# A change to a kernel

A Trainium2 kernel in raw Bass. Each change is traced through the code before it is run; then its result is given, and at the end why.

## The inputs

From the reference program:

~~~python
kernel_name = 'mk_pixart_resid_d1_seqx_r8_e7ac68'
~~~

The reference program's inputs, by name, type and shape:

~~~text
x: float32 [32, 128, 128]
ctx_1024: float32 [32, 128, 128]
condB_pt: float32 [32]
_lenS2: int32 [32]
L0_xcond_W_a: float32 [128, 128]
L0_xcond_W_c: float32 [128, 256]
L0_ffn_W_gate: float32 [128, 8]
L0_ffn_W_in: float32 [8, 128, 512]
L0_ffn_b_in: float32 [8, 512]
L0_ffn_W_out: float32 [8, 512, 128]
L0_ffn_b_out: float32 [8, 128]
~~~

## The kernel

This version passes the check below. Parts that the changes do not touch are left out, as marked.

~~~python
import numpy as np
import concourse.bass as bass
from concourse import mybir
from contextlib import ExitStack
F32 = mybir.dt.float32
F32R = mybir.dt.float32r
BF16 = mybir.dt.bfloat16
I32 = mybir.dt.int32
U32 = mybir.dt.uint32
U8 = mybir.dt.uint8
ALU = mybir.AluOpType
ACT = mybir.ActivationFunctionType
AX = mybir.AxisListType.X
P = 128
NB = 32
GB = 4
NG = NB // GB
NH = 2
HB = NB // NH
HG = NG // NH
E = 8
K = 2
M = 512
MC = M // P
ST = (HB * P * K + E * (P - 1)) // P
T = NH * ST
ROW = 132
TOKEN, SECOND = P, P + 1
NROWS = NB * P * K
SKIP = 65536.0
UN = 6
WCH = 512
FILLS = 3
EPS = 1e-5
WINDOW = 16.0
DEV_POW = 128.0
def build(nc, x, ctx_in, pt, lens, w_a, w_c, w_gate, w_in, b_in, w_out, b_out, out):
    slots = nc.dram_tensor("slots", [T * P, ROW], F32, kind="Internal").ap()
    eout = nc.dram_tensor("eout", [NROWS, P], F32, kind="Internal").ap()
    mask_d = nc.dram_tensor("mask_d", [NB, P], U8, kind="Internal").ap()
    gauss_d = nc.dram_tensor("gauss_d", [NB, P], F32, kind="Internal").ap()
    with ExitStack() as es:
        def sb(name, shape, dt=F32):
            return es.enter_context(nc.sbuf_tensor(name, shape, dt))
        def sem(name):
            return es.enter_context(nc.semaphore(name))
        bank = [es.enter_context(nc.psum_tensor(f"bank{i}", [P, 512], F32)) for i in range(8)]
# ... lines 48 to 50 left out
        p_H, p_hT, p_xT, p_Y = [bank[0], bank[1]], [bank[4], bank[5]], bank[7], [bank[6], bank[2]]
# ... lines 52 to 64 left out
        wraw = sb("wraw", [P, E * M])
        wi_hi, wi_lo = sb("wi_hi", [P, E * M], F32R), sb("wi_lo", [P, E * M], F32R)
        wo = sb("wo", [P, E * M])
        binb, boutb = sb("binb", [P, E * M]), sb("boutb", [P, E * P])
# ... lines 69 to 74 left out
        xs = sb("xs", [P, NB, P])
# ... lines 76 to 90 left out
        r1, r2, r3 = (sb(n, [P, HB, E]) for n in ("r1", "r2", "r3"))
        oh1, oh2 = sb("oh1", [P, HB, E]), sb("oh2", [P, HB, E])
        cnt = sb("cnt", [P, HB, E], BF16)
        m1, m2, k1, k2 = (sb(n, [P, HB]) for n in ("m1", "m2", "k1", "k2"))
        md, me, mw = (sb(n, [P, HB]) for n in ("md", "me", "mw"))
        wt = sb("wt", [P, K, NB])
        nexp, cover = sb("nexp", [P, E]), sb("cover", [P, E, 16])
        tiles_e, cum, base = sb("tiles_e", [P, E]), sb("cum", [P, E]), sb("base", [P, E])
        pos = sb("pos", [P, HB, E])
        slotf, slot = sb("slotf", [P, K, HB]), sb("slot", [P, K, NB], U32)
        ecmp, eraw = sb("ecmp", [P, ST, E]), sb("eraw", [P, ST])
        eidf, eidi = sb("eidf", [P, T]), sb("eidi", [P, T], I32)
        xin = [sb(f"xin{i}", [P, ROW]) for i in range(UN)]
        xhi = [sb(f"xhi{i}", [P, P], F32R) for i in range(2)]
        xlo = [sb(f"xlo{i}", [P, P], F32R) for i in range(2)]
        pre = [sb(f"pre{i}", [P, M]) for i in range(2)]
        hid = [sb(f"hid{i}", [P, M]) for i in range(2)]
        hT = [sb(f"hT{i}", [P, M]) for i in range(2)]
        ys = [sb(f"ys{i}", [P, P]) for i in range(UN)]
        dst = [sb(f"dst{i}", [P, 1], U32) for i in range(UN)]
        yb = wraw[:, 0:2 * K * GB * P].rearrange("p (a n d) -> p a n d", a=2, d=P)
        s_par, s_win, s_wst, s_wo = sem("s_par"), sem("s_win"), sem("s_wst"), sem("s_wo")
        s_x = [sem(f"s_x{a}") for a in range(2)]
        s_enc = [sem(f"s_enc{a}") for a in range(2)]
        s_winb = [sem(f"s_winb{a}") for a in range(2)]
        s_wraw = sem("s_wraw")
        s_bias = sem("s_bias")
        s_fill = [sem(f"s_fill{h}") for h in range(NH)]
        s_scat = [sem(f"s_scat{h}") for h in range(NH)]
        s_xin = [sem(f"s_xin{a}") for a in range(UN)]
        s_yst = [sem(f"s_yst{a}") for a in range(UN)]
        s_yb = [sem(f"s_yb{a}") for a in range(2)]
        s_out = sem("s_out")
        s_cst, s_id, s_fil2 = sem("s_cst"), sem("s_id"), sem("s_fil2")
        s_w1, s_w2, s_w3, s_g = sem("s_w1"), sem("s_w2"), sem("s_w3"), sem("s_g")
        s_wT, s_wTc = sem("s_wT"), sem("s_wTc")
        s_whi, s_wlo = sem("s_whi"), sem("s_wlo")
        names = ("st1 mv1 ve1 rs1 mr1 nb1 xn st2 mv2 ve2 rs2 xm row Tenc encc Txn xnc G Gc V Vc S msk nmx exp rinv al "
                 "Tal alc O tanh x1 Txm xmc gate logc").split()
        q = {n: sem("q_" + n) for n in names}
        s_sec, s_cnt, s_rank = sem("s_sec"), sem("s_cnt"), sem("s_rank")
        s_r, s_ra, s_rp, s_route = sem("s_r"), sem("s_ra"), sem("s_rp"), sem("s_route")
        t_xT, t_xhi, t_xlo, t_up, t_pre, t_gelu = (sem("t_" + n) for n in "xT xhi xlo up pre gelu".split())
        t_hT, t_hc, t_down, t_y, t_dst = (sem("t_" + n) for n in "hT hc down y dst".split())
        s_idle, s_rows = sem("s_idle"), sem("s_rows")
        s_f1, s_f2 = sem("s_f1"), sem("s_f2")
        block = es.enter_context(nc.Block())
        def wait(eng, s, value):
            if not (isinstance(value, int) and value <= 0):
                eng.wait_ge(s, value)
        def apart(eng, cell=0):
            if eng is nc.vector:
                nc.vector.memset(idle_v[:, cell:cell + 1], 0.0)
            else:
                nc.gpsimd.tensor_tensor(idle_p[:, :], mhalf[0:1, 0:1], mhalf[0:1, 0:1], ALU.add).then_inc(s_idle, 1)
        def live(k, r, d, n, u):
            v = r + d
            kk, rr = k + v // u, v % u
            return kk, rr, (not isinstance(kk, int)) or 0 <= kk * u + rr < n
        def tile_loop(eng, step):
            turns = (T - 2 * UN) // UN
            for u in range(2 * UN - 1):
                step(u // UN, u % UN)
            with eng.Fori(1, 1 + turns) as k:
                for r in range(UN - 1, 2 * UN - 1):
                    step(k + r // UN, r % UN)
            for u in range(2 * UN - 1 + turns * UN, T + 3):
                step(u // UN, u % UN)
        @block.sync
        def _(sp):
            sp.dma_start(ptc[:, :], pt.rearrange("(b o) -> b o", o=1)).then_inc(s_win, 16)
            sp.dma_start(lenc[:, :], lens.rearrange("(b o) -> b o", o=1)).then_inc(s_win, 16)
            def load_x(k, a):
                g = 2 * k + a
                wait(sp, s_x[a], 16 * k)
                sp.dma_start(xs[:, bass.ds(GB * g, GB), :],
                             x[bass.ds(GB * g, GB)].rearrange("b q h -> q b h")).then_inc(s_x[a], 16)
            def load_ctx(k, a):
                g = 2 * k + a
                wait(sp, q["Tenc"], g - 1)
                sp.dma_start(enc[:, a], ctx_in[bass.ds(GB * g, GB)].rearrange("b l h -> l b h")).then_inc(s_enc[a], 16)
            def load_window(k, a):
                g = 2 * k + a
                wait(sp, q["al"], g - 1)
                sp.dma_start(mk[:, a].rearrange("p b l -> p (b l)"),
                             mask_d[bass.ds(GB * g, GB), :].rearrange("b l -> (b l)").partition_broadcast(P)
                             ).then_inc(s_winb[a], 16)
                sp.dma_start(gs[:, a].rearrange("p b l -> p (b l)"),
                             gauss_d[bass.ds(GB * g, GB), :].rearrange("b l -> (b l)").partition_broadcast(P)
                             ).then_inc(s_winb[a], 16)
            def copy_rows(k, a):
                g = 2 * k + a
                sp.wait_ge(q["xm"], g + 1)
                sp.dma_start(rows[:, bass.ds(GB * g, GB), 0:P], xm[:, a]).then_inc(s_rows, 16)
                sp.wait_ge(s_rows, 16 * (g + 1))
            load_x(0, 0)
# ... lines 187 to 203 left out
            def step(k, r):
                kk, a, ok = live(k, r, 1, NG, 2)
                if ok:
                    load_ctx(kk, a)
                kk, a, ok = live(k, r, 1, NG, 2)
                if ok:
                    load_window(kk, a)
                kk, a, ok = live(k, r, -2, NG, 2)
                if ok:
                    copy_rows(kk, a)
                kk, a, ok = live(k, r, 3, NG, 2)
                if ok:
                    load_x(kk, a)
            step(1, 0)
            with sp.Fori(1, 2) as k:
                step(k, 1)
                step(k + 1, 0)
            for st in range(5, NG + 2):
                step(st // 2, st % 2)
            def load_tile(k, a):
                t = UN * k + a
                wait(sp, t_xT, t - UN + 1)
                wait(sp, t_dst, t - UN + 1)
                sp.dma_start(xin[a][:, :], slots[bass.ds(t * P, P), :]).then_inc(s_xin[a], 16)
            sp.wait_ge(s_scat[0], 16 * K * HB)
            for r in range(UN):
                load_tile(0, r)
            with sp.Fori(1, ST // UN) as k:
                for r in range(UN):
                    load_tile(k, r)
            for t in range(ST // UN * UN, ST):
                load_tile(t // UN, t % UN)
            sp.wait_ge(s_scat[1], 16 * K * HB)
            for t in range(ST, (ST // UN + 1) * UN):
                load_tile(t // UN, t % UN)
            with sp.Fori(ST // UN + 1, T // UN) as k:
                for r in range(UN):
                    load_tile(k, r)
            for t in range(T // UN * UN, T):
                load_tile(t // UN, t % UN)
            for a in range(UN):
                sp.wait_ge(s_yst[a], 16 * len(range(a, T, UN)))
            ev = eout.rearrange("(p n) d -> p n d", p=P)
            def load_y(k, a):
                g = 2 * k + a
                wait(sp, s_f2, g - 1)
                sp.dma_start(yb[:, a], ev[:, bass.ds(GB * K * g, GB * K), :]).then_inc(s_yb[a], 16)
            load_y(0, 0)
            load_y(0, 1)
            with sp.Fori(1, NG // 2) as k:
                load_y(k, 0)
                load_y(k, 1)
        @block.gpsimd
        def _(pool):
            g = nc.gpsimd
            g.iota(idx[:, :], [[1, P]], base=0, channel_multiplier=0, allow_small_or_imprecise_dtypes=True).then_inc(s_cst, 1)
            g.memset(mhalf[:, :], -0.5).then_inc(s_cst, 1)
            g.memset(epsc[:, :], EPS).then_inc(s_cst, 1)
            g.memset(mone[:, :], -1.0).then_inc(s_cst, 1)
            g.memset(ident[:, :], 0.0).then_inc(s_id, 1)
            g.memset(tri[:, :], 1.0).then_inc(s_id, 1)
            pool.wait_ge(s_id, 2)
            g.affine_select(out=ident[:, :], in_=ident[:, :], compare_op=ALU.not_equal, fill=1.0,
                            base=0, pattern=[[-1, P]], channel_multiplier=1).then_inc(s_id, 1)
# ... lines 268 to 273 left out
            g.iota(caps[:, :], [[P, 16]], base=0, channel_multiplier=0, allow_small_or_imprecise_dtypes=True).then_inc(s_cst, 1)
            g.iota(tilei[:, :], [[1, ST]], base=0, channel_multiplier=0, allow_small_or_imprecise_dtypes=True).then_inc(s_cst, 1)
            g.memset(filler[:, 0:P], 0.0).then_inc(s_fil2, 1)
            g.memset(filler[:, P:ROW], SKIP).then_inc(s_fil2, 1)
            g.iota(rows[:, :, TOKEN], [[K, NB]], base=0, channel_multiplier=K * NB,
                   allow_small_or_imprecise_dtypes=True).then_inc(s_cst, 1)
            g.memset(rows[:, :, SECOND + 1:ROW], 0.0).then_inc(s_cst, 1)
            def rstd(mv, ve, rs, a, s_mv, s_ve, s_rs, n):
                pool.wait_ge(s_mv, n)
                g.tensor_tensor(ve[:, a], mv[:, a, :, 1], epsc[:, :], ALU.add).then_inc(s_ve, 1)
                pool.wait_ge(s_ve, n)
                g.tensor_tensor(rs[:, a], ve[:, a], mhalf[:, :], ALU.pow).then_inc(s_rs, 1)
            def rstd1(kk, a):
                n = 2 * kk + a + 1
                rstd(mv1, ve1, rs1, a, q["mv1"], q["ve1"], q["rs1"], n)
                pool.wait_ge(q["rs1"], n)
                g.tensor_tensor(mr1[:, a], mv1[:, a, :, 0], rs1[:, a], ALU.mult).then_inc(q["mr1"], 1)
                pool.wait_ge(q["mr1"], n)
                g.tensor_tensor(nb1[:, a], mr1[:, a], mone[:, :], ALU.mult).then_inc(q["nb1"], 1)
            def step(k, r):
                kk, a, ok = live(k, r, -2, NG, 2)
                if ok:
                    rstd(mv2, ve2, rs2, a, q["mv2"], q["ve2"], q["rs2"], 2 * kk + a + 1)
                kk, a, ok = live(k, r, 2, NG, 2)
                if ok:
                    rstd1(kk, a)
            def split(k, a):
                i = 2 * k + a
                raw = wraw[:, bass.ds(i * WCH, WCH)]
                hi = wi_hi[:, bass.ds(i * WCH, WCH)]
                g.tensor_copy(hi, raw).then_inc(s_whi, 1)
                pool.wait_ge(s_whi, i + 1)
                g.tensor_tensor(wi_lo[:, bass.ds(i * WCH, WCH)], raw, hi.bitcast(F32), ALU.subtract).then_inc(s_wlo, 1)
            def scatter(h, n0, n1):
                for n in range(n0, n1):
                    for j in range(K):
                        g.indirect_dma_start(slots, bass.IndirectOffsetOnAxis(ap=slot[:, j, n:n + 1], axis=0),
                                             rows[:, n, :], None).then_inc(s_scat[h], 16)
            rstd1(0, 0)
            rstd1(0, 1)
# ... lines 314 to 324 left out
            pool.wait_ge(s_route, 1)
            pool.wait_ge(s_rows, 16 * HG)
            for i, (k, r) in enumerate(((3, 1), (4, 0), (4, 1))):
                scatter(0, i, i + 1)
# ... lines 329 to 332 left out
            pool.wait_ge(s_route, 2)
            pool.wait_ge(s_rows, 16 * NG)
            def store_y(k, r):
                kk, a, ok = live(k, r, -3, T, UN)
                if not ok:
                    return
                t = UN * kk + a
                pool.wait_ge(t_y, t + 1)
                pool.wait_ge(t_dst, t + 1)
                wait(pool, s_idle, t)
                apart(nc.gpsimd)
                g.indirect_dma_start(eout, bass.IndirectOffsetOnAxis(ap=dst[a][:, :], axis=0), ys[a][:, :], None,
                                     bounds_check=NROWS - 1, oob_is_err=False).then_inc(s_yst[a], 16)
            for i in range(HB):
                scatter(1, HB + i, HB + i + 1)
# ... lines 348 to 359 left out
        def _(act):
            sc = nc.scalar
            def fill(h, i):
                n = ST // FILLS
                act.dma_start(slots.rearrange("(h i p j) d -> h i p j d", h=NH, i=FILLS, p=P)[h, i],
                              filler[:, :].unsqueeze(1).to_broadcast([P, n, ROW])).then_inc(s_fill[h], 16)
            def load_wo(i):
                n = E // 4
                act.dma_start(wo[:, i * n * M:(i + 1) * n * M].rearrange("p (ec d) -> p ec d", d=P),
                              w_out[i * n:(i + 1) * n].rearrange("e (c m) d -> m (e c) d", m=P)).then_inc(s_wo, 16)
            act.wait_ge(s_w3, 1)
            sc.activation(gauss[:, :], dist2[:, :], ACT.Exp, scale=-1.0 / DEV_POW).then_inc(s_g, 1)
            act.wait_ge(s_wT, 3)
            for c in range(3):
                sc.activation(waT[:, :] if c == 0 else wcT[:, c - 1, :], bank[1][:, c * P:(c + 1) * P],
                              ACT.Copy).then_inc(s_wTc, 1)
            def evac(dst_ap, src, s_in, s_done, n):
                act.wait_ge(s_in, n)
                sc.activation(dst_ap, src.rearrange("p (b c) -> p b c", b=GB), ACT.Copy).then_inc(s_done, 1)
            def norm1(kk, a):
                g = 2 * kk + a
                act.wait_ge(q["nb1"], g + 1)
                for b in range(GB):
                    ins = sc.activation(xn[:, a, b, :], xs[:, bass.ds(GB * g + b, 1), :].squeeze(1), ACT.Identity,
                                        scale=rs1[:, a, b:b + 1], bias=nb1[:, a, b:b + 1])
                ins.then_inc(q["xn"], 1)
            def step(k, r):
                k0, a0, ok0 = live(k, r, 0, NG, 2)
                k1, a1, ok1 = live(k, r, -1, NG, 2)
                k2, a2, ok2 = live(k, r, -2, NG, 2)
                kn, an, okn = live(k, r, 1, NG, 2)
                g0, g1, g2 = 2 * k0 + a0, 2 * k1 + a1, 2 * k2 + a2
                if ok0:
                    evac(encT[:, :, :], p_encT[:, :], q["Tenc"], q["encc"], g0 + 1)
                    evac(xnT[:, a0], p_xnT[:, :], q["Txn"], q["xnc"], g0 + 1)
                    evac(Gs[:, :, :], p_G[:, :], q["G"], q["Gc"], g0 + 1)
                    evac(Vs[:, a0], p_V[:, :], q["V"], q["Vc"], g0 + 1)
                if ok1:
                    evac(alT[:, :, :], p_alT[:, :], q["Tal"], q["alc"], g1 + 1)
                if okn:
                    norm1(kn, an)
                if ok1:
                    act.wait_ge(q["O"], g1 + 1)
                    sc.activation(p_O[:, :], p_O[:, :], ACT.Tanh).then_inc(q["tanh"], 1)
                if ok2:
                    evac(xmT[:, :, :], p_xmT[:, :], q["Txm"], q["xmc"], g2 + 1)
                if ok0:
                    act.wait_ge(q["nmx"], g0 + 1)
                    for b in range(GB):
                        ins = sc.activation(ex[:, b, :], p_S[:, b * P:(b + 1) * P], ACT.Exp, bias=nmax[:, a0, b:b + 1],
                                            accum_out=ssum[:, a0, b:b + 1])
                    ins.then_inc(q["exp"], 1)
                if ok2:
                    act.wait_ge(q["gate"], g2 + 1)
                    sc.activation(logits[:, bass.ds(GB * g2, GB), :],
                                  p_log[:, 0:GB * E].rearrange("p (b e) -> p b e", b=GB), ACT.Copy).then_inc(q["logc"], 1)
            def gate_exp(h):
                act.wait_ge(s_ra, h + 1)
                sc.activation(me[:, :], md[:, :], ACT.Exp).then_inc(s_rp, 1)
            norm1(0, 0)
            step(0, 0)
            act.dma_start(wraw[:, :].rearrange("p (e m) -> p e m", e=E), w_in.rearrange("e d m -> d e m")).then_inc(s_wraw, 16)
            step(0, 1)
            act.wait_ge(s_fil2, 2)
            fill(0, 0)
            fill(0, 1)
            with act.Fori(1, 3) as k:
                step(k, 0)
                step(k, 1)
# ... lines 429 to 431 left out
            gate_exp(0)
            for i in range(FILLS):
                fill(1, i)
            load_wo(1)
            step(3, 1)
            load_wo(2)
            load_wo(3)
            step(4, 0)
            act.dma_start(binb[:, :], b_in.rearrange("e m -> (e m)").partition_broadcast(P)).then_inc(s_bias, 16)
            act.dma_start(boutb[:, :], b_out.rearrange("e m -> (e m)").partition_broadcast(P)).then_inc(s_bias, 16)
            step(4, 1)
            gate_exp(1)
            def tile_step(k, r):
                kk, a, ok = live(k, r, -1, T, UN)
                if ok:
                    t = UN * kk + a
                    act.wait_ge(t_pre, t + 1)
                    sc.activation(hid[a % 2][:, :], pre[a % 2][:, :], ACT.Gelu).then_inc(t_gelu, 1)
                    act.wait_ge(t_hT, t + 1)
                    wait(act, t_down, t - 1)
                    sc.activation(hT[a % 2][:, :], p_hT[a % 2][:, :], ACT.Copy).then_inc(t_hc, 1)
                kk, a, ok = live(k, r, 1, T, UN)
                if ok:
                    t = UN * kk + a
                    act.wait_ge(t_xT, t + 1)
                    wait(act, t_up, t - 1)
                    sc.activation(xhi[a % 2][:, :], p_xT[:, 0:P], ACT.Copy).then_inc(t_xhi, 1)
            act.wait_ge(t_xT, 1)
            sc.activation(xhi[0][:, :], p_xT[:, 0:P], ACT.Copy).then_inc(t_xhi, 1)
            tile_loop(act, tile_step)
            ov = out.rearrange("n q h -> q n h")
            def store(g):
                act.wait_ge(s_f2, g + 1)
                act.dma_start(ov[:, bass.ds(GB * g, GB), :], xs[:, bass.ds(GB * g, GB), :]).then_inc(s_out, 16)
            with act.Fori(0, NG) as g:
                store(g)
            act.wait_ge(s_out, 16 * NG)
        @block.vector
        def _(dve):
            v = nc.vector
            dve.wait_ge(s_win, 32)
            dve.wait_ge(s_cst, 1)
            v.tensor_copy(lenf[:, :], lenc[:, :]).then_inc(s_w1, 1)
            v.tensor_scalar(w_lo[:, :], ptc[:, :], -WINDOW, 0.0, ALU.add, ALU.max).then_inc(s_w1, 1)
            v.tensor_scalar(dist[:, :], idx[:, :], ptc[:, :], None, ALU.subtract).then_inc(s_w1, 1)
            dve.wait_ge(s_w1, 3)
            v.tensor_scalar(w_hi[:, :], ptc[:, :], WINDOW, lenf[:, :], ALU.add, ALU.min).then_inc(s_w2, 1)
            v.tensor_tensor(dist2[:, :], dist[:, :], dist[:, :], ALU.mult).then_inc(s_w3, 1)
            v.tensor_scalar(below[:, :], idx[:, :], w_lo[:, :], None, ALU.is_lt).then_inc(s_w2, 1)
            dve.wait_ge(s_w2, 2)
            v.tensor_scalar(above[:, :], idx[:, :], w_hi[:, :], None, ALU.is_gt).then_inc(s_w2, 1)
            dve.wait_ge(s_w2, 3)
            v.tensor_tensor(mask[:, :], above[:, :], below[:, :], ALU.max).then_inc(s_g, 1)
            def stats(src, st, mv, a, s_st, s_mv, n):
                for b in range(GB):
                    ins = v.bn_stats(st[:, a, b, :], src(b))
                ins.then_inc(s_st, 1)
                dve.wait_ge(s_st, n)
                apart(nc.vector, 2 if st is st1 else 3)
                for b in range(GB):
                    ins = v.bn_aggr(mv[:, a, b, :], st[:, a, b, :])
                ins.then_inc(s_mv, 1)
            def normalise(dstf, src, mv, rs, a, s_rs, s_done, n):
                dve.wait_ge(s_rs, n)
                for b in range(GB):
                    ins = v.tensor_scalar(dstf(b), src(b), mv[:, a, b, 0:1], rs[:, a, b:b + 1], ALU.subtract, ALU.mult)
                ins.then_inc(s_done, 1)
            def xsrc(g):
                return lambda b: xs[:, bass.ds(GB * g + b, 1), :].squeeze(1) if not isinstance(g, int) else xs[:, GB * g + b, :]
            def stats1(kk, a):
                g = 2 * kk + a
                dve.wait_ge(s_x[a], 16 * (kk + 1))
                stats(xsrc(g), st1, mv1, a, q["st1"], q["mv1"], g + 1)
            def step(k, r):
                k0, a0, ok0 = live(k, r, 0, NG, 2)
                k1, a1, ok1 = live(k, r, -1, NG, 2)
                k2, a2, ok2 = live(k, r, -2, NG, 2)
                kn, an, okn = live(k, r, 2, NG, 2)
                g0, g1, g2 = 2 * k0 + a0, 2 * k1 + a1, 2 * k2 + a2
                if ok2:
                    dve.wait_ge(q["tanh"], g2 + 1)
                    v.tensor_tensor(xs[:, bass.ds(GB * g2, GB), :], p_O[:, :].rearrange("p (b h) -> p b h", b=GB),
                                    xs[:, bass.ds(GB * g2, GB), :], ALU.add).then_inc(q["x1"], 1)
                    dve.wait_ge(q["x1"], g2 + 1)
                    apart(nc.vector, 0)
                    stats(xsrc(g2), st2, mv2, a2, q["st2"], q["mv2"], g2 + 1)
                if ok1:
                    dve.wait_ge(q["exp"], g1 + 1)
                    v.reciprocal(rinv[:, a1, :], ssum[:, a1, :]).then_inc(q["rinv"], 1)
                    dve.wait_ge(q["rinv"], g1 + 1)
                    for b in range(GB):
                        ins = v.scalar_tensor_tensor(al[:, b, :], ex[:, b, :], rinv[:, a1, b:b + 1], gs[:, a1, b, :],
                                                     ALU.mult, ALU.mult)
                    ins.then_inc(q["al"], 1)
                if ok2:
                    if isinstance(g2, int):
                        wait(dve, s_rows, 16 * (g2 - 1))
                    normalise(lambda b: xm[:, a2, b, :], xsrc(g2), mv2, rs2, a2, q["rs2"], q["xm"], g2 + 1)
                if ok0:
                    dve.wait_ge(q["S"], g0 + 1)
                    dve.wait_ge(s_winb[a0], 32 * (k0 + 1))
                    apart(nc.vector, 1)
                    sv = p_S[:, :].rearrange("p (b l) -> p b l", b=GB)
                    v.copy_predicated(sv, mk[:, a0], neg[:, :].rearrange("p (b l) -> p b l", b=GB)).then_inc(q["msk"], 1)
                    dve.wait_ge(q["msk"], g0 + 1)
                    v.tensor_reduce(nmax[:, a0, :], sv, AX, ALU.max, negate=True).then_inc(q["nmx"], 1)
                if okn:
                    stats1(kn, an)
# ... lines 540 to 547 left out
            def link(ins):
                links[0] += 1
                ins.then_inc(s_r, 1)
                dve.wait_ge(s_r, links[0])
            def wide(ap):
                return ap.unsqueeze(2).to_broadcast([P, HB, E])
            def route(h):
                dve.wait_ge(q["logc"], HG * (h + 1))
                dve.wait_ge(s_cst, 12)
                n = slice(HB * h, HB * (h + 1))
                lg = logits[:, n, :]
                rev = revidx[:, :].unsqueeze(1).to_broadcast([P, HB, E])
                def first_of(src, m, k, oh):
                    link(v.tensor_reduce(m[:, :], src, AX, ALU.max))
                    link(v.tensor_tensor(r1[:, :, :], src, wide(m[:, :]), ALU.is_equal))
                    link(v.tensor_tensor(r2[:, :, :], r1[:, :, :], rev, ALU.mult))
                    link(v.tensor_reduce(k[:, :], r2[:, :, :], AX, ALU.max))
                    link(v.tensor_tensor(oh[:, :, :], r2[:, :, :], wide(k[:, :]), ALU.is_equal))
                first_of(lg, m1, k1, oh1)
                link(v.scalar_tensor_tensor(r3[:, :, :], oh1[:, :, :], -3e38, lg, ALU.mult, ALU.add))
                first_of(r3[:, :, :], m2, k2, oh2)
                v.tensor_tensor(cnt[:, :, :], oh1[:, :, :], oh2[:, :, :], ALU.add).then_inc(s_cnt, 1)
                v.tensor_tensor(md[:, :], m2[:, :], m1[:, :], ALU.subtract).then_inc(s_ra, 1)
                v.tensor_scalar(rows[:, n, SECOND], k2[:, :], -1.0, float(E), ALU.mult, ALU.add).then_inc(s_sec, 1)
            def place(h):
                n = slice(HB * h, HB * (h + 1))
                dve.wait_ge(s_rank, h + 1)
                link(v.tensor_copy(nexp[:, :], p_cnt))
                link(v.tensor_tensor(cover[:, :, :], nexp[:, :].unsqueeze(2).to_broadcast([P, E, 16]),
                                     caps[:, :].unsqueeze(1).to_broadcast([P, E, 16]), ALU.is_gt))
                link(v.tensor_reduce(tiles_e[:, :], cover[:, :, :], AX, ALU.add))
                link(v.tensor_tensor_scan(cum[:, :], ones8[:, :], tiles_e[:, :], 0.0, ALU.mult, ALU.add))
                link(v.tensor_tensor(base[:, :], cum[:, :], tiles_e[:, :], ALU.subtract))
                link(v.tensor_scalar(nexp[:, :], base[:, :], float(P), float(P * ST * h), ALU.mult, ALU.add))
                link(v.tensor_tensor(pos[:, :, :], p_rank.rearrange("p (n e) -> p n e", e=E),
                                     nexp[:, :].unsqueeze(1).to_broadcast([P, HB, E]), ALU.add))
                link(v.tensor_tensor(r1[:, :, :], oh1[:, :, :], pos[:, :, :], ALU.mult))
                link(v.tensor_tensor(r2[:, :, :], oh2[:, :, :], pos[:, :, :], ALU.mult))
                link(v.tensor_reduce(slotf[:, 0, :], r1[:, :, :], AX, ALU.add))
                link(v.tensor_reduce(slotf[:, 1, :], r2[:, :, :], AX, ALU.add))
                link(v.tensor_copy(slot[:, :, n], slotf[:, :, :]))
                link(v.tensor_tensor(ecmp[:, :, :], cum[:, :].unsqueeze(1).to_broadcast([P, ST, E]),
                                     tilei[:, :].unsqueeze(2).to_broadcast([P, ST, E]), ALU.is_le))
                link(v.tensor_reduce(eraw[:, :], ecmp[:, :, :], AX, ALU.add))
                tt = slice(ST * h, ST * (h + 1))
                link(v.tensor_scalar(eidf[:, tt], eraw[:, :], float(E - 1), None, ALU.min))
                link(v.tensor_copy(eidi[:, tt], eidf[:, tt]))
                dve.wait_ge(s_rp, h + 1)
                link(v.tensor_scalar(md[:, :], me[:, :], 1.0, None, ALU.add))
                link(v.reciprocal(wt[:, 0, n], md[:, :]))
                v.tensor_tensor(wt[:, 1, n], me[:, :], wt[:, 0, n], ALU.mult).then_inc(s_route, 1)
            route(0)
            step(3, 0)
            place(0)
            step(3, 1)
            step(4, 0)
            step(4, 1)
            route(1)
            place(1)
            def tile_step(k, r):
                kk, a, ok = live(k, r, 0, T, UN)
                if ok:
                    dve.reg_load(expert[a], eidi[0:1, bass.ds(UN * kk + a, 1)])
                kk, a, ok = live(k, r, -3, T, UN)
                if ok:
                    t = UN * kk + a
                    ev = dve.snap(expert[a], min_val=0, max_val=E - 1)
                    dve.wait_ge(t_down, t + 1)
                    v.tensor_tensor(ys[a][:, :], p_Y[a % 2][:, 0:P], boutb[:, bass.ds(ev * P, P)], ALU.add).then_inc(t_y, 1)
                kk, a, ok = live(k, r, 0, T, UN)
                if ok:
                    t = UN * kk + a
                    ev = dve.snap(expert[a], min_val=0, max_val=E - 1)
                    dve.wait_ge(t_up, t + 1)
                    wait(dve, t_gelu, t - 1)
                    v.tensor_tensor(pre[a % 2][:, :], p_H[a % 2][:, :], binb[:, bass.ds(ev * M, M)], ALU.add).then_inc(t_pre, 1)
                kk, a, ok = live(k, r, 1, T, UN)
                if ok:
                    lo_x(UN * kk + a, a)
                kk, a, ok = live(k, r, -1, T, UN)
                if ok:
                    t = UN * kk + a
                    wait(dve, s_yst[a], 16 * kk)
                    v.tensor_scalar(dst[a][:, :], xin[a][:, SECOND:SECOND + 1], eidf[:, bass.ds(t, 1)],
                                    xin[a][:, TOKEN:TOKEN + 1], ALU.is_equal, ALU.add).then_inc(t_dst, 1)
            def lo_x(t, a):
                dve.wait_ge(t_xhi, t + 1)
                v.tensor_tensor(xlo[a % 2][:, :], p_xT[:, 0:P], xhi[a % 2][:, :].bitcast(F32), ALU.subtract).then_inc(t_xlo, 1)
            dve.wait_ge(s_bias, 32)
            expert = [dve.alloc_register(f"expert{a}") for a in range(UN)]
            lo_x(0, 0)
            tile_loop(dve, tile_step)
            def combine(k, a):
                g = 2 * k + a
                dve.wait_ge(s_yb[a], 16 * (k + 1))
                for j in range(K):
                    if j:
                        dve.wait_ge(s_f1, g + 1)
                    for b in range(GB):
                        xa = xs[:, bass.ds(GB * g + b, 1), :].squeeze(1)
                        ins = v.scalar_tensor_tensor(xa, yb[:, a, K * b + j, :], wt[:, j, bass.ds(GB * g + b, 1)], xa,
                                                     ALU.mult, ALU.add)
                    ins.then_inc(s_f1 if j == 0 else s_f2, 1)
            with dve.Fori(0, NG // 2) as k:
                combine(k, 0)
                combine(k, 1)
        @block.tensor
        def _(pe):
            mm, tr = nc.tensor.matmul, nc.tensor.transpose
            pe.wait_ge(s_par, 48)
            pe.wait_ge(s_id, 4)
            for c in range(3):
                tr(bank[1][:, c * P:(c + 1) * P], wa[:, :] if c == 0 else wc[:, (c - 1) * P:c * P],
                   ident[:, :]).then_inc(s_wT, 1)
            pe.wait_ge(s_wTc, 3)
            def transpose4(dst_p, src, s):
                for b in range(GB):
                    ins = tr(dst_p[:, b * P:(b + 1) * P], src[:, b, :], ident[:, :])
                ins.then_inc(s, 1)
            def step(k, r):
                k0, a0, ok0 = live(k, r, 0, NG, 2)
                k1, a1, ok1 = live(k, r, -1, NG, 2)
                k2, a2, ok2 = live(k, r, -2, NG, 2)
                g0, g1, g2 = 2 * k0 + a0, 2 * k1 + a1, 2 * k2 + a2
                if ok0:
                    pe.wait_ge(s_enc[a0], 16 * (k0 + 1))
                    transpose4(p_encT, enc[:, a0], q["Tenc"])
                    pe.wait_ge(q["xn"], g0 + 1)
                    transpose4(p_xnT, xn[:, a0], q["Txn"])
                    pe.wait_ge(q["encc"], g0 + 1)
                    mm(p_G[:, :], waT[:, :], encT[:, :, :].rearrange("p b l -> p (b l)"), start=True, stop=True).then_inc(q["G"], 1)
                    wait(pe, q["Vc"], g0)
                    for b in range(GB):
                        ins = mm(p_V[:, b * P:(b + 1) * P], encT[:, b, :], wcT[:, 0, :], start=True, stop=True)
                    ins.then_inc(q["V"], 1)
                if ok1:
                    pe.wait_ge(q["al"], g1 + 1)
                    transpose4(p_alT, al, q["Tal"])
                if ok0:
                    pe.wait_ge(q["xnc"], g0 + 1)
                    pe.wait_ge(q["Gc"], g0 + 1)
                    for b in range(GB):
                        ins = mm(p_S[:, b * P:(b + 1) * P], xnT[:, a0, b, :], Gs[:, b, :], start=True, stop=True)
                    ins.then_inc(q["S"], 1)
                if ok1:
                    pe.wait_ge(q["alc"], g1 + 1)
                    pe.wait_ge(q["Vc"], g1 + 1)
                    for b in range(GB):
                        o = p_O[:, b * P:(b + 1) * P]
                        mm(o, xnT[:, a1, b, :], wcT[:, 1, :], start=True, stop=False)
                        ins = mm(o, alT[:, b, :], Vs[:, a1, b, :], start=False, stop=True)
                    ins.then_inc(q["O"], 1)
                if ok2:
                    pe.wait_ge(q["xm"], g2 + 1)
                    transpose4(p_xmT, xm[:, a2], q["Txm"])
                    pe.wait_ge(q["xmc"], g2 + 1)
                    if isinstance(g2, int) and g2 == HG + 1:
                        pe.wait_ge(s_route, 1)
                    for b in range(GB):
                        ins = mm(p_log[:, b * E:(b + 1) * E], xmT[:, b, :], wg[:, :], start=True, stop=True)
                    ins.then_inc(q["gate"], 1)
            def rank(h):
                pe.wait_ge(s_cnt, h + 1)
                pe.wait_ge(q["logc"], (HG + 1, NG)[h])
                rk = p_rank.rearrange("p (n e) -> p n e", e=E)
                mm(rk, tri[:, :], cnt[:, :, :], start=True, stop=False)
                for n in range(1, HB):
                    mm(rk[:, n:HB, :], ones_b[:, :], cnt[:, 0:HB - n, :], start=False, stop=n == HB - 1)
                for n in range(HB):
                    ins = mm(p_cnt, ones_b[:, :], cnt[:, n, :], start=n == 0, stop=n == HB - 1)
                ins.then_inc(s_rank, 1)
            step(0, 0)
            step(0, 1)
            with pe.Fori(1, 3) as k:
                step(k, 0)
                step(k, 1)
            step(3, 0)
            rank(0)
            step(3, 1)
            step(4, 0)
            step(4, 1)
            rank(1)
            def x_transpose(t, kk, a):
                pe.wait_ge(s_xin[a], 16 * (kk + 1))
                tr(p_xT[:, 0:P], xin[a][:, 0:P], ident[:, :]).then_inc(t_xT, 1)
            expert = [pe.alloc_register(f"expert{a}") for a in range(UN)]
            def tile_step(k, r):
                kk, a, ok = live(k, r, 0, T, UN)
                if ok:
                    t = UN * kk + a
                    ev = pe.snap(expert[a], min_val=0, max_val=E - 1)
                    pe.wait_ge(t_xlo, t + 1)
                    h = p_H[a % 2][:, :]
                    mm(h, xhi[a % 2][:, :], wi_hi[:, bass.ds(ev * M, M)], start=True, stop=False)
                    mm(h, xlo[a % 2][:, :], wi_hi[:, bass.ds(ev * M, M)], start=False, stop=False)
                    mm(h, xhi[a % 2][:, :], wi_lo[:, bass.ds(ev * M, M)], start=False, stop=True).then_inc(t_up, 1)
                kk, a, ok = live(k, r, 1, T, UN)
                if ok:
                    pe.reg_load(expert[a], eidi[0:1, bass.ds(UN * kk + a, 1)])
                kk, a, ok = live(k, r, -1, T, UN)
                if ok:
                    t = UN * kk + a
                    pe.wait_ge(t_gelu, t + 1)
                    for c in range(MC):
                        ins = tr(p_hT[a % 2][:, c * P:(c + 1) * P], hid[a % 2][:, c * P:(c + 1) * P], ident[:, :])
                    ins.then_inc(t_hT, 1)
                kk, a, ok = live(k, r, 1, T, UN)
                if ok:
                    x_transpose(UN * kk + a, kk, a)
                kk, a, ok = live(k, r, -2, T, UN)
                if ok:
                    t = UN * kk + a
                    ev = pe.snap(expert[a], min_val=0, max_val=E - 1)
                    pe.wait_ge(t_hc, t + 1)
                    wait(pe, t_y, t - 1)
                    for c in range(MC):
                        ins = mm(p_Y[a % 2][:, 0:P], hT[a % 2][:, c * P:(c + 1) * P], wo[:, bass.ds(ev * M + c * P, P)],
                                 start=c == 0, stop=c == MC - 1)
                    ins.then_inc(t_down, 1)
            pe.wait_ge(s_wlo, E * M // WCH)
            pe.wait_ge(s_wo, 64)
            pe.wait_ge(q["Gc"], NG)
            pe.wait_ge(q["x1"], NG)
            pe.wait_ge(q["xmc"], NG)
            x_transpose(0, 0, 0)
            pe.reg_load(expert[0], eidi[0:1, 0:1])
            tile_loop(pe, tile_step)
def kernel(x, ctx_1024, condB_pt, _lenS2, L0_xcond_W_a, L0_xcond_W_c, L0_ffn_W_gate, L0_ffn_W_in, L0_ffn_b_in,
           L0_ffn_W_out, L0_ffn_b_out):
    import numpy as _np
    import concourse.bacc as _bacc
    from concourse import mybir as _mybir
    from concourse.bass_utils import run_bass_kernel_spmd as _run
    ins = dict(x=x, ctx=ctx_1024, pt=condB_pt, lens=_lenS2, w_a=L0_xcond_W_a, w_c=L0_xcond_W_c, w_gate=L0_ffn_W_gate,
               w_in=L0_ffn_W_in, b_in=L0_ffn_b_in, w_out=L0_ffn_W_out, b_out=L0_ffn_b_out)
    nc = _bacc.Bacc("TRN2", target_bir_lowering=False, num_devices=1)
    arrays, args = {}, []
    for name, a in ins.items():
        a = _np.ascontiguousarray(a)
        arrays[f"in_{name}"] = a
        args.append(nc.dram_tensor(f"in_{name}", a.shape, _mybir.dt.from_np(a.dtype), kind="ExternalInput").ap())
    o = nc.dram_tensor("out", (NB, P, P), F32, kind="ExternalOutput").ap()
    build(nc, *args, o)
    r = _run(nc, [arrays], core_ids=[0])
    return r.results[0]["out"]
~~~

## The check

Each version is built for the chip and then run in the instruction-level simulator with its race detector on. The run must end, and the outputs must be finite and agree with the reference within bounds. A version can fail by a data race, a semaphore race, a deadlock, NaN or inf, wrong values, a read of memory that it has not written, or a refusal by the build. The simulator fills memory that was never written with NaN and refuses most reads of bytes that still belong to an earlier tile.

## Change 1, to the kernel above

~~~diff
--- before.py
+++ after.py
@@ -108,7 +108,7 @@
         hT = [sb(f"hT{i}", [P, M]) for i in range(2)]
         ys = [sb(f"ys{i}", [P, P]) for i in range(UN)]
         dst = [sb(f"dst{i}", [P, 1], U32) for i in range(UN)]
-        yb = wraw[:, 0:2 * K * GB * P].rearrange("p (a n d) -> p a n d", a=2, d=P)
+        yb = wraw[:, :].rearrange("p (a n d) -> p a n d", a=HG, d=P)
         s_par, s_win, s_wst, s_wo = sem("s_par"), sem("s_win"), sem("s_wst"), sem("s_wo")
         s_x = [sem(f"s_x{a}") for a in range(2)]
         s_enc = [sem(f"s_enc{a}") for a in range(2)]
@@ -119,8 +119,8 @@
         s_scat = [sem(f"s_scat{h}") for h in range(NH)]
         s_xin = [sem(f"s_xin{a}") for a in range(UN)]
         s_yst = [sem(f"s_yst{a}") for a in range(UN)]
-        s_yb = [sem(f"s_yb{a}") for a in range(2)]
-        s_out = sem("s_out")
+        s_yb = [sem(f"s_yb{a}") for a in range(HG)]
+        s_out, s_out0 = sem("s_out"), sem("s_out0")
         s_cst, s_id, s_fil2 = sem("s_cst"), sem("s_id"), sem("s_fil2")
         s_w1, s_w2, s_w3, s_g = sem("s_w1"), sem("s_w2"), sem("s_w3"), sem("s_g")
         s_wT, s_wTc = sem("s_wT"), sem("s_wTc")
@@ -134,6 +134,7 @@
         t_hT, t_hc, t_down, t_y, t_dst = (sem("t_" + n) for n in "hT hc down y dst".split())
         s_idle, s_rows = sem("s_idle"), sem("s_rows")
         s_f1, s_f2 = sem("s_f1"), sem("s_f2")
+        ov = out.rearrange("n q h -> q n h")
         block = es.enter_context(nc.Block())
         def wait(eng, s, value):
             if not (isinstance(value, int) and value <= 0):
@@ -147,13 +148,19 @@
             v = r + d
             kk, rr = k + v // u, v % u
             return kk, rr, (not isinstance(kk, int)) or 0 <= kk * u + rr < n
-        def tile_loop(eng, step):
-            turns = (T - 2 * UN) // UN
+        turns = (T - 2 * UN) // UN
+        def tile_loop(eng, step, late=None):
             for u in range(2 * UN - 1):
                 step(u // UN, u % UN)
-            with eng.Fori(1, 1 + turns) as k:
+            split_at = 1 + turns - HG if late else 1 + turns
+            with eng.Fori(1, split_at) as k:
                 for r in range(UN - 1, 2 * UN - 1):
                     step(k + r // UN, r % UN)
+            if late:
+                with eng.Fori(split_at, 1 + turns) as k:
+                    for i, r in enumerate(range(UN - 1, 2 * UN - 1)):
+                        step(k + r // UN, r % UN)
+                        late(k - split_at, i)
             for u in range(2 * UN - 1 + turns * UN, T + 3):
                 step(u // UN, u % UN)
         @block.sync
@@ -236,23 +243,29 @@
             sp.wait_ge(s_scat[1], 16 * K * HB)
             for t in range(ST, (ST // UN + 1) * UN):
                 load_tile(t // UN, t % UN)
-            with sp.Fori(ST // UN + 1, T // UN) as k:
+            k0 = T // UN - HG
+            with sp.Fori(ST // UN + 1, k0) as k:
+                for r in range(UN):
+                    load_tile(k, r)
+            ev = eout.rearrange("(p n) d -> p n d", p=P)
+            def load_y(g, a):
+                sp.dma_start(yb[:, a], ev[:, GB * K * g:GB * K * (g + 1), :]).then_inc(s_yb[a], 16)
+            for a in range(UN):
+                sp.wait_ge(s_yst[a], 16 * len(range(a, ST, UN)))
+            for g in range(HG):
+                load_y(g, g)
+            with sp.Fori(k0, T // UN) as k:
                 for r in range(UN):
                     load_tile(k, r)
             for t in range(T // UN * UN, T):
                 load_tile(t // UN, t % UN)
+            sp.wait_ge(s_f2, HG)
+            sp.dma_start(ov[:, 0:HB, :], xs[:, 0:HB, :]).then_inc(s_out0, 16)
             for a in range(UN):
                 sp.wait_ge(s_yst[a], 16 * len(range(a, T, UN)))
-            ev = eout.rearrange("(p n) d -> p n d", p=P)
-            def load_y(k, a):
-                g = 2 * k + a
-                wait(sp, s_f2, g - 1)
-                sp.dma_start(yb[:, a], ev[:, bass.ds(GB * K * g, GB * K), :]).then_inc(s_yb[a], 16)
-            load_y(0, 0)
-            load_y(0, 1)
-            with sp.Fori(1, NG // 2) as k:
-                load_y(k, 0)
-                load_y(k, 1)
+            for g in range(HG, NG):
+                load_y(g, g - HG)
+            sp.wait_ge(s_out0, 16)
         @block.gpsimd
         def _(pool):
             g = nc.gpsimd
@@ -441,31 +454,30 @@
             act.dma_start(boutb[:, :], b_out.rearrange("e m -> (e m)").partition_broadcast(P)).then_inc(s_bias, 16)
             step(4, 1)
             gate_exp(1)
+            def hi_x(t, a):
+                act.wait_ge(t_xT, t + 1)
+                sc.activation(xhi[a % 2][:, :], p_xT[:, 0:P], ACT.Copy).then_inc(t_xhi, 1)
             def tile_step(k, r):
                 kk, a, ok = live(k, r, -1, T, UN)
                 if ok:
                     t = UN * kk + a
-                    act.wait_ge(t_pre, t + 1)
-                    sc.activation(hid[a % 2][:, :], pre[a % 2][:, :], ACT.Gelu).then_inc(t_gelu, 1)
                     act.wait_ge(t_hT, t + 1)
                     wait(act, t_down, t - 1)
                     sc.activation(hT[a % 2][:, :], p_hT[a % 2][:, :], ACT.Copy).then_inc(t_hc, 1)
-                kk, a, ok = live(k, r, 1, T, UN)
-                if ok:
-                    t = UN * kk + a
-                    act.wait_ge(t_xT, t + 1)
-                    wait(act, t_up, t - 1)
-                    sc.activation(xhi[a % 2][:, :], p_xT[:, 0:P], ACT.Copy).then_inc(t_xhi, 1)
-            act.wait_ge(t_xT, 1)
-            sc.activation(xhi[0][:, :], p_xT[:, 0:P], ACT.Copy).then_inc(t_xhi, 1)
+                kk, a, ok = live(k, r, 0, T, UN)
+                if ok:
+                    act.wait_ge(t_pre, UN * kk + a + 1)
+                    sc.activation(hid[a % 2][:, :], pre[a % 2][:, :], ACT.Gelu).then_inc(t_gelu, 1)
+                kk, a, ok = live(k, r, 2, T, UN)
+                if ok:
+                    hi_x(UN * kk + a, a)
+            hi_x(0, 0)
+            hi_x(1, 1)
             tile_loop(act, tile_step)
-            ov = out.rearrange("n q h -> q n h")
-            def store(g):
+            with act.Fori(HG, NG) as g:
                 act.wait_ge(s_f2, g + 1)
                 act.dma_start(ov[:, bass.ds(GB * g, GB), :], xs[:, bass.ds(GB * g, GB), :]).then_inc(s_out, 16)
-            with act.Fori(0, NG) as g:
-                store(g)
-            act.wait_ge(s_out, 16 * NG)
+            act.wait_ge(s_out, 16 * HG)
         @block.vector
         def _(dve):
             v = nc.vector
@@ -604,10 +616,9 @@
             step(4, 1)
             route(1)
             place(1)
+            def load_expert(kk, a):
+                dve.reg_load(expert[a], eidi[0:1, bass.ds(UN * kk + a, 1)])
             def tile_step(k, r):
-                kk, a, ok = live(k, r, 0, T, UN)
-                if ok:
-                    dve.reg_load(expert[a], eidi[0:1, bass.ds(UN * kk + a, 1)])
                 kk, a, ok = live(k, r, -3, T, UN)
                 if ok:
                     t = UN * kk + a
@@ -623,34 +634,102 @@
                     v.tensor_tensor(pre[a % 2][:, :], p_H[a % 2][:, :], binb[:, bass.ds(ev * M, M)], ALU.add).then_inc(t_pre, 1)
                 kk, a, ok = live(k, r, 1, T, UN)
                 if ok:
-                    lo_x(UN * kk + a, a)
-                kk, a, ok = live(k, r, -1, T, UN)
+                    load_expert(kk, a)
+                kk, a, ok = live(k, r, 0, T, UN)
                 if ok:
                     t = UN * kk + a
                     wait(dve, s_yst[a], 16 * kk)
                     v.tensor_scalar(dst[a][:, :], xin[a][:, SECOND:SECOND + 1], eidf[:, bass.ds(t, 1)],
                                     xin[a][:, TOKEN:TOKEN + 1], ALU.is_equal, ALU.add).then_inc(t_dst, 1)
+                kk, a, ok = live(k, r, 2, T, UN)
+                if ok:
+                    lo_x(UN * kk + a, a)
             def lo_x(t, a):
                 dve.wait_ge(t_xhi, t + 1)
                 v.tensor_tensor(xlo[a % 2][:, :], p_xT[:, 0:P], xhi[a % 2][:, :].bitcast(F32), ALU.subtract).then_inc(t_xlo, 1)
+            def add_y(g, j, b, ybuf):
+                n = GB * g + b
+                xa = xs[:, n, :] if isinstance(n, int) else xs[:, bass.ds(n, 1), :].squeeze(1)
+                w = wt[:, j, n:n + 1] if isinstance(n, int) else wt[:, j, bass.ds(n, 1)]
+                return v.scalar_tensor_tensor(xa, ybuf, w, xa, ALU.mult, ALU.add)
+            def late(g, i):
+                def ybuf(b, j):
+                    return yb[:, :, K * b + j, :][:, bass.ds(g, 1), :].squeeze(1)
+                if i < GB:
+                    if i == 0:
+                        for a in range(HG):
+                            dve.wait_ge(s_yb[a], 16)
+                    add_y(g, 0, i, ybuf(i, 0)).then_inc(s_f1, 1)
+                    if i:
+                        dve.wait_ge(s_f1, GB * g + i)
+                        ins = add_y(g, 1, i - 1, ybuf(i - 1, 1))
+                elif i == GB:
+                    dve.wait_ge(s_f1, GB * g + GB)
+                    add_y(g, 1, GB - 1, ybuf(GB - 1, 1)).then_inc(s_f2, 1)
+            def load_expert(kk, a):
+                dve.reg_load(expert[a], eidi[0:1, bass.ds(UN * kk + a, 1)])
+            def tile_step(k, r):
+                kk, a, ok = live(k, r, -3, T, UN)
+                if ok:
+                    t = UN * kk + a
+                    ev = dve.snap(expert[a], min_val=0, max_val=E - 1)
+                    dve.wait_ge(t_down, t + 1)
+                    v.tensor_tensor(ys[a][:, :], p_Y[a % 2][:, 0:P], boutb[:, bass.ds(ev * P, P)], ALU.add).then_inc(t_y, 1)
+                kk, a, ok = live(k, r, 0, T, UN)
+                if ok:
+                    t = UN * kk + a
+                    ev = dve.snap(expert[a], min_val=0, max_val=E - 1)
+                    dve.wait_ge(t_up, t + 1)
+                    wait(dve, t_gelu, t - 1)
+                    v.tensor_tensor(pre[a % 2][:, :], p_H[a % 2][:, :], binb[:, bass.ds(ev * M, M)], ALU.add).then_inc(t_pre, 1)
+                kk, a, ok = live(k, r, 1, T, UN)
+                if ok:
+                    load_expert(kk, a)
+                kk, a, ok = live(k, r, 0, T, UN)
+                if ok:
+                    t = UN * kk + a
+                    wait(dve, s_yst[a], 16 * kk)
+                    v.tensor_scalar(dst[a][:, :], xin[a][:, SECOND:SECOND + 1], eidf[:, bass.ds(t, 1)],
+                                    xin[a][:, TOKEN:TOKEN + 1], ALU.is_equal, ALU.add).then_inc(t_dst, 1)
+                kk, a, ok = live(k, r, 2, T, UN)
+                if ok:
+                    lo_x(UN * kk + a, a)
+            def lo_x(t, a):
+                dve.wait_ge(t_xhi, t + 1)
+                v.tensor_tensor(xlo[a % 2][:, :], p_xT[:, 0:P], xhi[a % 2][:, :].bitcast(F32), ALU.subtract).then_inc(t_xlo, 1)
+            def add_y(g, j, b, ybuf):
+                n = GB * g + b
+                xa = xs[:, n, :] if isinstance(n, int) else xs[:, bass.ds(n, 1), :].squeeze(1)
+                w = wt[:, j, n:n + 1] if isinstance(n, int) else wt[:, j, bass.ds(n, 1)]
+                return v.scalar_tensor_tensor(xa, ybuf, w, xa, ALU.mult, ALU.add)
+            def late(g, i):
+                def ybuf(b, j):
+                    return yb[:, :, K * b + j, :][:, bass.ds(g, 1), :].squeeze(1)
+                if i < GB:
+                    if i == 0:
+                        for a in range(HG):
+                            dve.wait_ge(s_yb[a], 16)
+                    add_y(g, 0, i, ybuf(i, 0)).then_inc(s_f1, 1)
+                    if i:
+                        dve.wait_ge(s_f1, GB * g + i)
+                        ins = add_y(g, 1, i - 1, ybuf(i - 1, 1))
+                elif i == GB:
+                    dve.wait_ge(s_f1, GB * g + GB)
+                    add_y(g, 1, GB - 1, ybuf(GB - 1, 1)).then_inc(s_f2, 1)
             dve.wait_ge(s_bias, 32)
             expert = [dve.alloc_register(f"expert{a}") for a in range(UN)]
+            load_expert(0, 0)
             lo_x(0, 0)
-            tile_loop(dve, tile_step)
-            def combine(k, a):
-                g = 2 * k + a
-                dve.wait_ge(s_yb[a], 16 * (k + 1))
-                for j in range(K):
-                    if j:
-                        dve.wait_ge(s_f1, g + 1)
-                    for b in range(GB):
-                        xa = xs[:, bass.ds(GB * g + b, 1), :].squeeze(1)
-                        ins = v.scalar_tensor_tensor(xa, yb[:, a, K * b + j, :], wt[:, j, bass.ds(GB * g + b, 1)], xa,
-                                                     ALU.mult, ALU.add)
-                    ins.then_inc(s_f1 if j == 0 else s_f2, 1)
-            with dve.Fori(0, NG // 2) as k:
-                combine(k, 0)
-                combine(k, 1)
+            lo_x(1, 1)
+            tile_loop(dve, tile_step, late)
+            for g in range(HG, NG):
+                dve.wait_ge(s_yb[g - HG], 32)
+                for b in range(GB):
+                    add_y(g, 0, b, yb[:, g - HG, K * b, :]).then_inc(s_f1, 1)
+                for b in range(GB):
+                    dve.wait_ge(s_f1, GB * g + b + 1)
+                    ins = add_y(g, 1, b, yb[:, g - HG, K * b + 1, :])
+                ins.then_inc(s_f2, 1)
         @block.tensor
         def _(pe):
             mm, tr = nc.tensor.matmul, nc.tensor.transpose
@@ -751,7 +830,7 @@
                     for c in range(MC):
                         ins = tr(p_hT[a % 2][:, c * P:(c + 1) * P], hid[a % 2][:, c * P:(c + 1) * P], ident[:, :])
                     ins.then_inc(t_hT, 1)
-                kk, a, ok = live(k, r, 1, T, UN)
+                kk, a, ok = live(k, r, 2, T, UN)
                 if ok:
                     x_transpose(UN * kk + a, kk, a)
                 kk, a, ok = live(k, r, -2, T, UN)
@@ -770,6 +849,8 @@
             pe.wait_ge(q["x1"], NG)
             pe.wait_ge(q["xmc"], NG)
             x_transpose(0, 0, 0)
+            pe.wait_ge(t_xlo, 1)
+            x_transpose(1, 0, 1)
             pe.reg_load(expert[0], eidi[0:1, 0:1])
             tile_loop(pe, tile_step)
 def kernel(x, ctx_1024, condB_pt, _lenS2, L0_xcond_W_a, L0_xcond_W_c, L0_ffn_W_gate, L0_ffn_W_in, L0_ffn_b_in,
~~~

### Trace

1. The diff, hunk by hunk.
 - `yb` becomes a view of all of `wraw`: four slots in place of two.
 - `s_yb` goes from 2 to `HG` = 4 semaphores; `s_out0` is added; `ov` moves up.
 - `tile_loop` gains `late`, splitting the steady loop at `1 + turns - HG`.
 - Sync: half-0 `load_y` goes in before the last tile loads, an early store of batches 0 to 15 on `s_out0`, and half-1 `load_y` after all stores.
 - Scalar: `hi_x` runs two tiles ahead; Gelu moves from tile u-1 to tile u; `wait(act, t_up, t - 1)` goes; final stores cover groups 4 to 7.
 - Vector: expert loads one ahead, `dst` at distance 0, `lo_x` at distance 2, `late` adds half-0 results, the tail adds half 1. A block of functions is defined twice.
 - Tensor: `x_transpose` at distance 2 and a prologue transpose of tile 1. These use `p_xT` (bank 7), `t_xT`, `t_xhi`, `t_xlo`.

2. Constants. `ST` = (4096 + 1016) // 128 = 39, `T` = 78, `turns` = 11. The prologue does u = 0..10, the loop k = 1..11 does u = 11..76, the tail u = 77..80. `split_at` = 8, so `late` runs for k = 8..11, g = 0..3, during u = 53..76. Every u is still visited once.

3. `yb`: 4 x 8 x 128 = 4096 = `E * M`, so the shape is exact. Are the raw weights finished with? PE waits `s_wlo` for 8 before the tile loop, and `load_y` waits on stores that follow from PE's work. Closed.

4. Is half 0 of `eout` complete when read? Sync waits `16 * len(range(a, ST, UN))`: 7 stores for a = 0, 1, 2 and 6 for a = 3, 4, 5, which is tiles 0..38. A later store on the same `s_yst[a]` cannot increment early, since `dst[a]` for it waits `16 * kk` first. Rows are p*64 + 2n plus 0 or 1, so batches 0..15 fill columns 0..31 and `load_y` for g = 0..3 reads exactly 0..31. Tiles 39 on write columns 32..63, disjoint. Closed.

5. Does sync stall the pipeline there? `k0` = 9, so tiles up to 53 are already issued; storing tile 38 needs tiles no later than about 43. The DVE's `late` at u = 53 waits `s_yb`, whose loads are issued before tile 54. No cycle.

6. `late` counts. For g, four adds with j = 0 take `s_f1` from 4g to 4g+4; the add with j = 1 for batch i-1 waits 4g+i, which covers batch i-1 on the strictly FIFO engine. The `i == GB` branch waits 4g+4 and raises `s_f2`. After g = 3, `s_f1` = 16, `s_f2` = 4. The tail waits 4g+b+1 from 17 on. `s_yb[a]` passes 16 only after sync has seen `s_f2` at 4, so the waits for 16 and 32 are distinct. The refill of `yb` is likewise behind `s_f2`. Operands are SBUF fp32 from partition 0 and `wt` is a per-partition scalar. Closed.

7. `hi_x(u+2)` overwrites `xhi[u % 2]`, read by the matmuls of tile u, with the `t_up` wait removed. Still ordered? In scalar step u, `hi_x(u+2)` follows `act.wait_ge(t_pre, UN * kk + a + 1)`; `pre` of tile u follows `dve.wait_ge(t_up, t + 1)`. So the matmuls of u are done. `xlo` on DVE follows the same `t_up` wait. Closed.

8. `p_hT`, `hid`, `p_H`. PE transposes `hid` of u-1 after `t_gelu` >= u; `p_hT` of u-3 was evacuated before PE's `t_hc` wait in step u-1. Gelu u overwrites `hid` of u-2 after scalar has seen `t_hT` >= u. Matmul u overwrites `p_H` of u-2, whose `pre` precedes the `t_gelu` >= u-1 seen in PE step u-1. Closed.

9. `dst` of tile u reads `xin[a]`; `lo_x(u)` ran two steps earlier behind `t_xhi`, which follows `t_xT`, which follows `s_xin`. Reload waits `t_xT` and `t_dst`. Closed.

10. Now `p_xT`: one region, `bank[7][:, 0:P]`, for every tile. Writer: `tr(p_xT[:, 0:P], xin[a][:, 0:P], ident[:, :]).then_inc(t_xT, 1)`. Readers: `hi_x` on scalar and `lo_x` on vector. What keeps the transpose of t+1 off the readers of t? Before the change it was the `pe.wait_ge(t_xlo, t + 1)` in front of tile t's matmuls, because the transpose of t+1 came later in that same step.

11. After the change, first trip. PE: `x_transpose(0, 0, 0)`; `pe.wait_ge(t_xlo, 1)`; `x_transpose(1, 0, 1)`. That pair is sound: tile 0's readers are done. Then step 0: `pe.wait_ge(t_xlo, t + 1)` with t = 0 asks for 1, already met. Three matmuls of tile 0, a `reg_load`, no `hid` transposes (tile -1), then `x_transpose` of tile 2. It waits only for `s_xin[2]` >= 16. Tile 2 is among the first six loads, with no dependence on tile 1's readers. So tile 2 is written into bank 7 with no requirement that `t_xlo` be 2.

12. Meanwhile `hi_x(1, 1)` on scalar waits `t_xT` >= 2 and reads bank 7; `lo_x(1, 1)` on vector waits `t_xhi` >= 2 and reads it again. Does either finish before PE's transpose 2 by some other route? PE has waited on nothing from either reader of tile 1. Not closed.

13. Middle trip, u = 20. PE waits `t_xlo` >= 21 (tile 20), then `t_gelu` >= 20 (tile 19), then transposes tile 22 over tile 21. In scalar step 19, `hi_x(21)` comes after the Gelu of 19; in vector step 19, `lo_x(21)` comes after `pre` of 19. Thus `t_gelu` >= 20 implies neither. The later `t_hc` wait in the step comes after the transpose. `s_xin` for tile 22 follows `t_xT` and `t_dst` >= 17, also too old. The hole is in every step until the last transpose, tile 77 at u = 75.

14. Consequence. The PE write and the scalar or vector read share bank 7, all partitions. The Trainium skill's PSUM page says two engines on one bank and quadrant are not arbitrated and raise a collision, and that semaphores must guard by bank. Semaphore counts still advance, so no hang comes before it.

15. The rest: the duplicated vector functions merely rebind names before `tile_loop(dve, tile_step, late)`. `load_expert(u+1)` writes a slot last used by tile u-5, whose last use at u-2 has passed. `s_out0` is waited at the end. Nothing here fails.

16. Ranking: the only fault found is the unordered reuse of `p_xT`. It exists on every schedule from tile 2 on, well before `late` or the output stores. Wrong values could also follow, but the race detector should report the unordered PSUM pair first. The forecast is a data race on bank 7 between PE's transpose of tile 2 and the reads of tile 1.

Verdict before the run: it fails with a data race (chance of passing: 4 in 100).

### Result

The version failed with a data race.

~~~text
PsumBankConflict: PSUM bank conflict (core 0): PE WRITE(bank7) and the earlier Activation READ(bank7) both use PSUM bank 7, partitions 0-31, and nothing orders them: the earlier instruction is Activation instruction #149 and engine PE is only synchronized with Activation instructions through #148.
Prior Instruction I-1401 : ACT Activation wait:S[t_xT]>=2 out=[dt.float32r@xhi1_set:[[128, 128], [1, 128]]] in=[dt.float32@bank7_set:[[512, 128], [1, 128]], 0, 1, 0] func=ActivationFunctionType.Copy  update:S[t_xhi]++1
Current Instruction I-3554 :  PE Matmult wait:S[s_xin2]>=16 out=[dt.float32@bank7_set:[[512, 128], [1, 128]]] in=[dt.float32@ident_set:[[128, 128], [1, 128]], dt.float32@xin2_set:[[132, 128], [1, 128]]] start_tensor_calc=True stop_tensor_calc=True is_transpose=True tile_size=(128, 128) tile_position=(0, 0)  update:S[t_xT]++1
~~~

## Trying a fix

Steps 11 and 12 found it: Activation #149 reads bank7 for tile 1, while PE's tile 2 transpose waits only `s_xin2`. `x_transpose` must wait `t_xlo` >= t. Against step 13, `turns` = 11 also transposes nonexistent tile 78 at u = 76; ten turns leave that step to the guarded tail.

~~~diff
--- before.py
+++ after.py
@@ -149,5 +149,5 @@
             kk, rr = k + v // u, v % u
             return kk, rr, (not isinstance(kk, int)) or 0 <= kk * u + rr < n
-        turns = (T - 2 * UN) // UN
+        turns = (T - 2 * UN - 1) // UN
         def tile_loop(eng, step, late=None):
             for u in range(2 * UN - 1):
@@ -808,4 +808,5 @@
             rank(1)
             def x_transpose(t, kk, a):
+                wait(pe, t_xlo, t)
                 pe.wait_ge(s_xin[a], 16 * (kk + 1))
                 tr(p_xT[:, 0:P], xin[a][:, 0:P], ident[:, :]).then_inc(t_xT, 1)
~~~

Each transpose now follows both readers of the preceding tile, since `lo_x` waits `t_xhi`; those readers need no later PE step. Ten turns avoid the impossible `s_xin[0]` wait for 224. The risk is `late` starting at u = 47: loading tile 53 needs `t_dst` 48, which that vector step supplies just before `late`. No cycle appears, though left-out Pool lines and later simulated code keep some doubt. Chance of passing: 85 in 100.

The patched version passed the check.

The run confirms both hunks together; neither ran alone, nor on a chip. The patch cures the faults but keeps tile t's transpose behind the reads of tile t-1: two banks for `p_xT`, alternating by tile, would allow that overlap. The prologue's `pe.wait_ge(t_xlo, 1)` is now redundant. "also transposes nonexistent tile 78" is inexact: PE would wait for 224 with 208 available, and never reach that transpose.

## Why change 1 failed

The rule, from the Trainium skill's PSUM page, is that two engines on one bank and quadrant need ordering. Before the change, step u's `pe.wait_ge(t_xlo, t + 1)` stood before the transpose of u+1; moving that transpose to u+2 left the wait one tile short.

On a chip, the page says, the hardware does not arbitrate, so overlap raises a collision and can corrupt reads; even without overlap in time, tile 1 could be overwritten before it is read. So the hazard is real on a chip.

The second rule, from the code, is that `live` tests bounds for integer `kk` alone, so the steady loop must end before its largest lookahead passes `T` - 1.

The trace in hindsight. The forecast was right for the reported fault, and steps 11 and 12 decided it.

Step 13's "until the last transpose, tile 77 at u = 75" holds for the transposes that can run, but it misses that the loop also attempts tile 78 at u = 76. Its wait cannot be met, because slot 0 gets 13 loads, so PE would hang there; that hang was not run alone. Step 15's "Nothing here fails" is true of the items it lists, but step 16's "the only fault found" left this second one out. In the patched version `turns` is 65 // 6 = 10, the loop ends at u = 70, and the integer tail drops tile 78.

The race of `lo_x` with the transpose follows from the code; the message does not name it.

To carry over. When a producer is moved further ahead of its readers, recompute the wait that guards each buffer it overwrites, by the number of tiles that the buffer holds. Check also that the largest tile number that the steady loop reaches by lookahead stays below the tile count where the bounds test is skipped for loop registers.
